# A change to a kernel

A Trainium2 kernel in raw Bass. Each change is traced through the code before it is run; then its result is given, and at the end why.

## The inputs

From the reference program:

~~~python
kernel_name = 'mk_macaron_d1_jaxref_r8_6ac093'
~~~

The reference program's inputs, by name, type and shape:

~~~text
L0_attn_x: float32 [1, 2048, 256]
L0_attn_ln1_w: float32 [256]
L0_attn_ln1_b: float32 [256]
L0_attn_ln2_w: float32 [256]
L0_attn_ln2_b: float32 [256]
L0_attn_time_decay: float32 [256]
L0_attn_time_first: float32 [256]
L0_attn_tmk: float32 [256]
L0_attn_tmv: float32 [256]
L0_attn_tmr: float32 [256]
L0_attn_Wk: float32 [256, 256]
L0_attn_Wv: float32 [256, 256]
L0_attn_Wr: float32 [256, 256]
L0_attn_Wo: float32 [256, 256]
L0_attn_cmk: float32 [256]
L0_attn_cmr: float32 [256]
L0_attn_Wck: float32 [1024, 256]
L0_attn_Wcv: float32 [256, 1024]
L0_attn_Wcr: float32 [256, 256]
L0_ffn_lut: float32 [16]
L0_ffn_gate_idx: int32 [688, 256]
L0_ffn_up_idx: int32 [688, 256]
L0_ffn_down_idx: int32 [256, 688]
~~~

## The kernel

This version passes the check below. Parts that the changes do not touch are left out, as marked.

~~~python
from contextlib import ExitStack
import concourse.bass as bass
from concourse import mybir
P = 128
F32 = mybir.dt.float32
F32R = mybir.dt.float32r
I32 = mybir.dt.int32
ALU = mybir.AluOpType
ACT = mybir.ActivationFunctionType
T, C, I, H = 2048, 256, 688, 1024
EPS = 1e-5
NEG_INF = -1e38
CT = 256
NC = T // CT
TT = CT // P
KC = C // P
W = TT * C
IP = 3
KI = 2 * IP
IPAD = KI * P
ILAST = I - (KI - 1) * P
KH = H // P
HP = KH // 2
HID = KH + 2
LUT = 16
PARAMS = ["ln1_w", "ln1_b", "ln2_w", "ln2_b", "time_decay", "time_first", "tmk", "tmv", "tmr", "cmk", "cmr"]
SQUARE = ["Wk", "Wv", "Wr", "Wo", "Wcr"]
LOOP0, LOOP1 = 4, NC
def need(eng, sem, value):
    if isinstance(value, int) and value <= 0:
        return
    eng.wait_ge(sem, value)
def upto(per, index, count):
    if isinstance(count, int) and count <= 0:
        return 0
    return per * (count - 1) + index + 1
def build(nc, x, params, lut, idx_gate, idx_up, idx_down, square, wck, wcv, out):
    with ExitStack() as ctx:
        def sb(name, shape, dt=F32):
            return ctx.enter_context(nc.sbuf_tensor(name, [P, *shape], dt))
        def sem(name):
            return ctx.enter_context(nc.semaphore(name))
        gu = [[ctx.enter_context(nc.psum_tensor(f"gu{i}{j}", [P, 2, CT], F32)) for j in range(2)] for i in range(2)]
        bankA = ctx.enter_context(nc.psum_tensor("bankA", [P, 2, CT], F32))
        bankB = ctx.enter_context(nc.psum_tensor("bankB", [P, 2, CT], F32))
        bankC = ctx.enter_context(nc.psum_tensor("bankC", [P, 2, CT], F32))
        bankT = ctx.enter_context(nc.psum_tensor("bankT", [P, 2, CT], F32))
# ... lines 48 to 67 left out
        hid = [sb(f"hid{s}", [HID, CT], F32R) for s in ("_hi", "_lo")]
        x1 = sb("x1", [TT, C])
        EARLY = len(SQUARE) * W + KC * H + KH * C + W
        with nc.sbuf_tensor("early", [P, EARLY], F32) as early:
# ... lines 72 to 79 left out
        rstd = sb("rstd", [4, TT])
        nbias = sb("nbias", [4, TT])
        warm = sb("warm", [TT])
        nmean = sb("nmean", [4, TT])
        veps2, scale2, shift2 = (sb(n, [2, TT]) for n in ("veps2", "scale2", "shift2"))
        DECODE = 2 * KC * I + KI * C + 2 * 8 * W
        region = sb("region", [DECODE])
        at = [0]
        def take(*shape):
            n = 1
            for s in shape:
                n *= s
            v = region[:, at[0]:at[0] + n]
            at[0] += n
            if len(shape) == 2:
                v = v.rearrange("p (a b) -> p a b", a=shape[0])
            if len(shape) == 3:
                v = v.rearrange("p (a b c) -> p a b c", a=shape[0], b=shape[1])
            return v
        idx_gu = take(2, KC, I).bitcast(I32)
        idx_dn = take(KI, C).bitcast(I32)
        leaves = [take(8, W), take(8, W)]
        bit0 = [z12_tok[:].rearrange("p a b -> p (a b)").bitcast(I32), early[:, len(SQUARE) * W:(len(SQUARE) + 1) * W].bitcast(I32)]
        mask = x1[:].rearrange("p a b -> p (a b)").bitcast(I32)
        end = at[0]
        at[0] = 0
        xn1 = take(KC, CT + 1)
        xn2 = take(KC, CT + 1)
        dx = take(KC, CT)
        xm = take(2, W)
        state = take(3, KC, CT + 1)
        ng = take(KC, CT)
        ex = take(4, KC, CT)
        er = take(KC, CT)
        kv_m = take(KC, CT)
        n1 = take(KC, CT)
        n2 = take(KC, CT)
        y = take(TT, C)
        x1k = take(TT, C)
        x2 = take(TT, C)
        x12 = take(TT, C)
        th = take(TT, C)
        x3 = take(TT, C)
        out_sb = take(TT, C)
        assert at[0] <= end
        raw_sq = [early[:, j * W:(j + 1) * W].rearrange("p (a b) -> p a b", a=KC) for j in range(len(SQUARE))]
        at_ck, at_cv = (len(SQUARE) + 1) * W, (len(SQUARE) + 1) * W + KC * H
# ... lines 127 to 130 left out
        s_x, s_out = sem("s_x"), sem("s_out")
        g_ident, g_clear, g_leaf, g_wlo, g_raw = (sem(f"g_{n}") for n in ("ident", "clear", "leaf", "wlo", "raw"))
        v_init, v_clear, v_lutd, v_bit, v_mask, v_sel, v_raw = (sem(f"v_{n}") for n in ("init", "clear", "lutd", "bit", "mask", "sel", "raw"))
        a_leaf, a_whi, a_dec, a_raw = (sem(f"a_{n}") for n in ("leaf", "whi", "dec", "raw"))
        v_st, v_mv = [[sem(f"v_{n}{k}") for k in range(4)] for n in ("st", "mv")]
        g_ve, g_pw, g_rs = [[sem(f"g_{n}{k}") for k in range(4)] for n in ("ve", "pw", "rs")]
# ... lines 137 to 158 left out
        def pcol(name, k):
            return par[:, PARAMS.index(name), k:k + 1]
        def flat(t):
            return t[:].rearrange("p a b -> p (a b)") if len(t.shape) == 3 else t
        def ck_bank(p):
            return gu[BANKS[TILES.index(("M", p))]][p % 2]
        TILES = [("M", 0), ("M", 1), ("M", 2), ("M", 3), ("A", 0), ("A", 1), ("A", 2), ("C", 0), ("C", 1), ("C", 2)]
        BANKS = [0, 0, 1, 1, 0, 1, 0, 1, 0, 1]
        SLOTS = [i % 2 for i in range(len(TILES))]
        PLACES = [1, 2, 3, 4, 0, 1, 2, 3, 4, 0]
        LAG = {"A": 0, "M": 2, "C": 2}
        def hid_at(stage, k):
            return 2 * PLACES[TILES.index((stage, k // 2))] + k % 2
        def hid_pair(tile):
            q = 2 * PLACES[TILES.index(tile)]
            return slice(q, q + 2)
        def last_user(slot_of, tile, it):
            i = TILES.index(tile)
            for back, js in ((0, range(i - 1, -1, -1)), (1, range(len(TILES) - 1, -1, -1))):
                for j in js:
                    c = it - back - LAG[TILES[j][0]]
                    there = 0 <= c < NC if isinstance(c, int) else True
                    if slot_of[j] == slot_of[i] and there:
                        return TILES[j], c
            return None
        product_of = {"A": v_h[0], "C": v_h[1], "M": v_h2}
        lo_of = {"A": g_hl[0], "C": g_hl[1], "M": g_h2l}
        def wait_slot(eng, slot_of, tile, it, sem_of):
            before = last_user(slot_of, tile, it)
            if before is not None:
                (stage, p), c = before
                need(eng, sem_of[stage], upto(HP if stage == "M" else IP, p, c + 1))
        slices = []
# ... lines 192 to 198 left out
        NSL = len(slices)
        ACT_LEAVES = 4
# ... lines 201 to 203 left out
        NRAW, NSQ = len(raws), len(SQUARE)
        BETWEEN = {4: 0, 6: 1, 8: 2}
        def two(t, cols):
            return t[:, 0:2 * cols].rearrange("p (k c) -> p k c", k=2)
        block = ctx.enter_context(nc.Block())
        @block.sync
        def _(sp):
            sp.dma_start(lutb[:], lut).then_inc(l_lut, 16)
            def load_x(a):
                need(sp, v_x1, a)
                sp.dma_start(x_in[:], x[bass.ds(a * CT, CT), :].rearrange("(t p) c -> p t c", p=P)).then_inc(s_x, 16)
            for p in range(IP):
                c0, c1 = p * 2 * P, min((p + 1) * 2 * P, I)
                for m, idx in enumerate((idx_gate, idx_up)):
                    sp.dma_start(idx_gu[:, m, :, c0:c1], idx[:, :, c0:c1]).then_inc(l_idx[p], 16)
                if p == 0:
                    load_x(0)
                    sp.dma_start(par[:], params).then_inc(l_par, 16)
            sp.wait_ge(g_clear, 1)
            sp.dma_start(idx_dn[:, 0:KI - 1], idx_down[0:(KI - 1) * P].rearrange("(k p) c -> p k c", p=P)).then_inc(l_dn, 16)
            sp.dma_start(idx_dn[0:ILAST, KI - 1], idx_down[(KI - 1) * P:I]).then_inc(l_dn, 16)
            for j in range(len(SQUARE)):
                sp.dma_start(raw_sq[j], square[:, j]).then_inc(l_raw, 16)
            for k in range(KC):
                sp.dma_start(raw_ck[k], wck[:, k]).then_inc(l_raw, 16)
            for k in range(KH // 2):
                sp.dma_start(raw_cv[k], wcv[:, 2 * k:2 * k + 2]).then_inc(l_raw, 16)
            def store(d):
                sp.wait_ge(v_out, d + 1)
                sp.dma_start(out[bass.ds(d * CT, CT), :].rearrange("(t p) c -> p t c", p=P), out_sb).then_inc(s_out, 16)
            for a in range(1, LOOP0):
                load_x(a)
            store(0)
            with sp.Fori(LOOP0, LOOP1) as it:
                load_x(it)
                store(it - 3)
            for d in range(NC - 3, NC):
                store(d)
            sp.wait_ge(s_out, 16 * NC)
        @block.tensor
        def _(pe):
            def product(parts, lo_waits, terms):
                for half in range(2):
                    if half == 1:
                        for s, v in lo_waits:
                            pe.wait_ge(s, v)
                    for n, (o, weight, acts, stationary) in enumerate(terms):
                        for w, x in (((0, 0), (1, 0)) if half == 0 else ((0, 1),)):
                            l, m = (weight[w], acts[x]) if stationary == "weight" else (acts[x], weight[w])
                            first = half == 0 and n == 0 and w == 0 and parts[0]
                            last = half == 1 and n == len(terms) - 1 and parts[1]
                            mm = pe.matmul(o, l, m, start=first, stop=last, skip_group_check=True)
                return mm
            def feat(bank, weight, cols, acts):
                return [(bank[:, i, :], [u[:, k, c0:c0 + P] for u in weight], [h[:, k, :] for h in acts], "weight")
                        for i, c0 in enumerate(cols) for k in range(KC)]
            def tok(bank, weight, acts, tiles):
                return [(bank[:, t, :], [u[:, kw, :] for u in weight], [h[:, ka, t * P:(t + 1) * P] for h in acts], "acts")
                        for kw, ka in tiles for t in range(TT)]
            def transposes(k, c, src, free_sem, free_count):
                pe.wait_ge(a_z[k], c + 1)
                need(pe, free_sem, free_count)
                for t in range(TT):
                    for f in range(KC):
                        mm = pe.transpose(bankT[:, f, t * P:(t + 1) * P], src[:, t, f * P:(f + 1) * P], ident[:])
                mm.then_inc(p_t[k], 1)
            def time_mix(b, j):
                bank, done, free_sem, count = (
                    (bankA, p_k, a_th, b),
                    (bankB, p_v, v_x1, b + 1),
                    (bankC, p_r, v_out, b - 1))[j]
                pe.wait_ge(a_xmh, upto(3, j, b + 1))
                need(pe, free_sem, count)
                product((True, True), [(v_xml, upto(3, j, b + 1))],
                        feat(bank, [w[:, j] for w in w_sq], (0, P), [h[:, j] for h in mix])).then_inc(done, 1)
            def cv(c, free_sem, count):
                pe.wait_ge(free_sem, count)
                for g in range(HP):
                    pe.wait_ge(a_h2h, upto(HP, g, c + 1))
                    mm = product((g == 0, g == HP - 1), [(g_h2l, upto(HP, g, c + 1))],
                                 tok(bankA, w_cv, hid, [(k, hid_at("M", k)) for k in (2 * g, 2 * g + 1)]))
                mm.then_inc(p_cv, 1)
            def gate_up(tile, c, it):
                s, p = "AC".index(tile[0]), tile[1]
                bank, z = gu[BANKS[TILES.index(tile)]], (z0, z3)[s]
                wait_slot(pe, BANKS, tile, it, product_of)
                for m, w in enumerate((w_gate, w_up)):
                    lo_waits = [(v_zl[(0, 3)[s]], c + 1)] if p == 0 and m == 0 else []
                    mm = product((True, True), lo_waits, feat(bank[m], w, (2 * p * P, (2 * p + 1) * P), z))
                mm.then_inc(p_gu[s], 1)
            def down(s, c, bank, pairs):
                for p in pairs:
                    pe.wait_ge(a_hh[s], upto(IP, p, c + 1))
                    mm = product((p == 0, p == IP - 1), [(g_hl[s], upto(IP, p, c + 1))],
                                 tok(bank, w_down, hid, [(k, hid_at("AC"[s], k)) for k in (2 * p, 2 * p + 1)]))
                if pairs[-1] == IP - 1:
                    mm.then_inc(p_dn[s], 1)
            def att_out(b, free_sem, count):
                pe.wait_ge(a_ath, b + 1)
                pe.wait_ge(free_sem, count)
                product((True, True), [(v_atl, b + 1)], tok(bankA, [w[:, 3] for w in w_sq], att, [(k, k) for k in range(KC)])
                        ).then_inc(p_wo, 1)
            def cr(c):
                pe.wait_ge(a_cmh, upto(2, 0, c + 1))
                pe.wait_ge(v_x2, c + 1)
                product((True, True), [(v_cml, upto(2, 0, c + 1))],
                        tok(bankA, [w[:, 4] for w in w_sq], [h[:, 0] for h in cmix], [(k, k) for k in range(KC)])
                        ).then_inc(p_cr, 1)
            def ck(c, g, it):
                if g == 0:
                    pe.wait_ge(a_cmh, upto(2, 1, c + 1))
                if g % 2 == 0:
                    wait_slot(pe, BANKS, ("M", g), it, product_of)
                product((True, True), [(v_cml, upto(2, 1, c + 1))] if g == 0 else [],
                        feat(ck_bank(g), w_ck, (2 * g * P, (2 * g + 1) * P), [h[:, 1] for h in cmix])).then_inc(p_ck, 1)
            def iteration(it, A, B, C_, D):
                a, b, c, d = it, it - 1, it - 2, it - 3
                if D:
                    pe.wait_ge(a_er, c + 1 if C_ else NC)
                    down(1, d, bankC, (0, 1))
                if D:
                    down(1, d, bankC, (2,))
                if B:
                    transposes(1, b, z12_tok, a_xn2, c + 1)
# ... lines 328 to 361 left out
                if A:
                    if B:
                        pe.wait_ge(v_n2, b + 1)
                    else:
                        pe.wait_ge(a_whi, NSL - 1)
                        pe.wait_ge(g_wlo, NSL - 1)
                    down(0, a, bankB, (0, 1))
                if C_:
                    pe.wait_ge(a_zh[3], c + 1)
                    gate_up(("C", 0), c, it)
                if A:
                    if A and not B:
                        pe.wait_ge(a_whi, NSL)
                        pe.wait_ge(g_wlo, NSL)
                    down(0, a, bankB, (2,))
                if B:
                    att_out(b, *((v_t3, c + 1) if C_ else (v_ng, b + 1)))
                if C_:
                    gate_up(("C", 1), c, it)
                    gate_up(("C", 2), c, it)
                if B:
                    transposes(2, b, z12_tok, *((v_zl[3], c + 1) if C_ else (v_zl[0], a + 1)))
            pe.wait_ge(g_ident, 2)
            iteration(0, True, False, False, False)
            iteration(1, True, True, False, False)
            iteration(2, True, True, True, False)
            iteration(3, True, True, True, True)
            with pe.Fori(LOOP0, LOOP1) as it:
                iteration(it, True, True, True, True)
            iteration(NC, False, True, True, True)
            iteration(NC + 1, False, False, True, True)
            iteration(NC + 2, False, False, False, True)
        @block.scalar
        def _(act):
            def split_hi(dst, src):
                return act.copy(dst, src)
            def decode(between, start):
                def leaves_of(n):
                    cols = slices[n][3]
                    act.wait_ge(v_bit, n + 1)
                    need(act, g_wlo, n - 1)
                    for j in range(ACT_LEAVES):
                        ins = act.activation(leaves[n % 2][:, j, 0:2 * cols], bit0[n % 2][:, 0:2 * cols], ACT.Identity,
                                             bias=lutb[:, 2 * j:2 * j + 1], scale=lutd[:, j:j + 1])
                    ins.then_inc(a_leaf, 1)
                def hi_of(n):
                    act.wait_ge(v_sel, 3 * (n + 1))
                    split_hi(slices[n][1], two(leaves[n % 2][:, 0], slices[n][3])).then_inc(a_whi, 1)
                leaves_of(0)
                start()
                leaves_of(1)
                for n in range(NSL):
                    hi_of(n)
                    if n + 2 < NSL:
                        leaves_of(n + 2)
                    if n + 1 in BETWEEN:
                        between(BETWEEN[n + 1])
            def split_raws():
                act.wait_ge(l_raw, 16 * NRAW)
                for raw, hi, _ in raws:
                    split_hi(hi, raw).then_inc(a_raw, 1)
            def normalise(k, c, dst, src, free):
                act.wait_ge(g_rs[k], c + 1)
                for s, v in free:
                    need(act, s, v)
                scale, shift = (rstd[:, k], nbias[:, k]) if k != 1 else (scale2[:, 1], shift2[:, 1])
                for t in range(TT):
                    ins = act.activation(dst[:, t, :], src[:, t, :], ACT.Identity, bias=shift[:, t:t + 1],
                                         scale=scale[:, t:t + 1])
                ins.then_inc(a_z[k], 1)
            def affine(k, c, xn, cy, done, wn, bn, free):
                for s, v in free:
                    need(act, s, v)
                act.copy(xn[:, :, 0:1], xn[:, :, CT:CT + 1]).then_inc(cy, 1)
                act.wait_ge(p_t[k], c + 1)
                act.wait_ge(cy, c + 1)
                for f in range(KC):
                    ins = act.activation(xn[:, f, 1:CT + 1], bankT[:, f, :], ACT.Identity, bias=pcol(bn, f), scale=pcol(wn, f))
                ins.then_inc(done, 1)
            def iteration(it, A, B, C_, D):
# ... lines 442 to 444 left out
                if D:
                    hidden_hi(("C", 2), d, [(p_dn[0], b + 1 if B else NC)])
                if B:
                    normalise(1, b, z12_tok, x1, [(p_t[2], c + 1)])
                if C_:
                    mix_hi(cmix, c, 0, 2, v_cm, a_cmh, p_cr, c)
# ... lines 451 to 456 left out
                if C_:
                    act.wait_ge(p_cr, c + 1)
                    need(act, v_x3, c)
                    act.activation(th, bankA[:], ACT.Tanh, scale=0.5).then_inc(a_th, 1)
                if C_:
                    relu(c, 0, it)
# ... lines 463 to 465 left out
                if C_:
                    relu(c, 1, it)
                    hidden_hi(("M", 0), c, free)
                if A:
                    act.wait_ge(p_t[0], a + 1)
# ... lines 471 to 474 left out
                if C_:
                    relu(c, 2, it)
                    hidden_hi(("M", 1), c, free)
                if B:
                    mix_hi(mix, b, 2, 3, v_xm, a_xmh, p_r, b)
                if C_:
                    relu(c, 3, it)
                    hidden_hi(("M", 2), c, free)
                    hidden_hi(("M", 3), c, free)
                if B:
                    act.activation(warm[:], mhalf[:], ACT.Exp)
# ... lines 486 to 498 left out
                    need(act, v_de, b)
                    act.activation(flat(er), flat(bankC), ACT.Exp, scale=-1.0).then_inc(a_er, 1)
                free = [(p_cv, c + 1)] if C_ else [(p_dn[0], a)]
                if A:
                    silu(("A", 0), a, it)
                    silu(("A", 1), a, it)
                    hidden_hi(("A", 0), a, [(p_dn[1], d + 1)])
                if C_:
                    normalise(3, c, z03_tok, x3, [(p_t[0], a + 1) if A else (p_t[3], c)])
                if A:
                    hidden_hi(("A", 1), a, free)
                    silu(("A", 2), a, it)
                if C_:
                    act.wait_ge(p_t[3], c + 1)
                    need(act, p_gu[1], upto(IP, IP - 1, c))
                    split_hi(z3[0][:], bankT[:]).then_inc(a_zh[3], 1)
                if A:
                    hidden_hi(("A", 2), a, free)
                if B:
                    act.wait_ge(v_at, b + 1)
                    need(act, p_wo, b)
                    split_hi(att[0][:], n1).then_inc(a_ath, 1)
                if C_:
                    silu(("C", 0), c, it)
                    hidden_hi(("C", 0), c, free)
                    silu(("C", 1), c, it)
                if B:
                    normalise(2, b, z12_tok, x2, [(p_t[1], b + 1)])
                if C_:
                    hidden_hi(("C", 1), c, free)
                    silu(("C", 2), c, it)
            def mix_hi(operand, c, j, per, ready, done, free_sem, count):
                act.wait_ge(ready, upto(per, j, c + 1))
                need(act, free_sem, count)
                split_hi(operand[0][:, j], xm3(j % 2)).then_inc(done, 1)
            def silu(tile, c, it):
                s, i = "AC".index(tile[0]), TILES.index(tile)
                act.wait_ge(p_gu[s], upto(IP, tile[1], c + 1))
                wait_slot(act, SLOTS, tile, it, product_of)
                act.activation(sil[:, SLOTS[i]], flat(gu[BANKS[i]][0]), ACT.Silu).then_inc(a_sil[s], 1)
            def relu(c, g, it):
                act.wait_ge(p_ck, upto(HP, g, c + 1))
                wait_slot(act, SLOTS, ("M", g), it, product_of)
                act.activation(sil[:, SLOTS[TILES.index(("M", g))]], flat(ck_bank(g)), ACT.Relu).then_inc(a_rl, 1)
            def hidden_hi(tile, c, free):
                stage, p = tile
                per, ready, done = {"A": (IP, v_h[0], a_hh[0]), "C": (IP, v_h[1], a_hh[1]), "M": (HP, v_h2, a_h2h)}[stage]
                act.wait_ge(ready, upto(per, p, c + 1))
                for fs, fv in free:
                    need(act, fs, fv)
                whole = hval[:, SLOTS[TILES.index(tile)]].rearrange("p (a b) -> p a b", a=2)
                split_hi(hid[0][:, hid_pair(tile)], whole).then_inc(done, 1)
            def xm3(j):
                return xm[:, j].rearrange("p (a b) -> p a b", a=2)
            act.wait_ge(l_par, 16)
            act.activation(wdec[:], par[:, PARAMS.index("time_decay"), :], ACT.Exp).then_inc(a_dec, 1)
            act.wait_ge(l_lut, 16)
            act.wait_ge(v_lutd, 1)
            def start():
                normalise(0, 0, z03_tok, x_in, [])
                act.wait_ge(p_t[0], 1)
                split_hi(z0[0][:], bankT[:]).then_inc(a_zh[0], 1)
            def between(p):
                silu(("A", p), 0, 0)
                hidden_hi(("A", p), 0, [])
            decode(between, start)
            split_raws()
            act.wait_ge(v_clear, 1)
            act.wait_ge(v_init, 3)
            iteration(1, True, True, False, False)
            iteration(2, True, True, True, False)
            iteration(3, True, True, True, True)
            with act.Fori(LOOP0, LOOP1) as it:
                iteration(it, True, True, True, True)
            iteration(NC, False, True, True, True)
            iteration(NC + 1, False, False, True, True)
            iteration(NC + 2, False, False, False, True)
        @block.vector
        def _(dve):
            def lo(dst, whole, hi):
                return dve.tensor_tensor(dst, whole, hi.bitcast(F32), ALU.subtract)
            def prologue():
                dve.wait_ge(l_lut, 16)
                dve.tensor_tensor(lutd[:], lutb[:, 1:LUT:2], lutb[:, 0:LUT:2], ALU.subtract).then_inc(v_lutd, 1)
                dve.wait_ge(g_ident, 2)
            def constants():
                dve.wait_ge(a_dec, 1)
                dve.tensor_scalar(wdec[:], wdec[:], -1.0, None, ALU.mult).then_inc(v_init, 1)
                dve.wait_ge(v_init, 1)
                dve.tensor_tensor(upw[:], wdec[:], par[:, PARAMS.index("time_first"), :], ALU.add).then_inc(v_init, 1)
                dve.wait_ge(v_init, 2)
                dve.tensor_scalar(nupw[:], upw[:], -1.0, None, ALU.mult).then_inc(v_init, 1)
            def decode(between, start):
                def bit(n):
                    idx, _, _, cols, loaded = slices[n]
                    dve.wait_ge(loaded, 32)
                    need(dve, a_leaf, n - 1)
                    need(dve, g_leaf, n - 1)
                    dve.tensor_scalar(two(bit0[n % 2], cols), idx, 1, None, ALU.bitwise_and).then_inc(v_bit, 1)
                bit(0)
                start()
                for n in range(NSL):
                    idx, _, _, cols, _ = slices[n]
                    if n + 1 < NSL:
                        bit(n + 1)
                    if n in BETWEEN:
                        between(BETWEEN[n])
                    tree = leaves[n % 2]
                    for lev in range(3):
                        m = 3 * n + lev
                        need(dve, v_sel, m)
                        dve.tensor_scalar(two(mask, cols), idx, 2 << lev, None, ALU.bitwise_and).then_inc(v_mask, 1)
                        dve.wait_ge(v_mask, m + 1)
                        if lev == 0:
                            dve.wait_ge(a_leaf, n + 1)
                            dve.wait_ge(g_leaf, n + 1)
                        st = 1 << lev
                        dve.copy_predicated(tree[:, 0:8:2 * st, 0:2 * cols],
                                            mask[:, 0:2 * cols].unsqueeze(1).to_broadcast([P, 4 >> lev, 2 * cols]),
                                            tree[:, st:8:2 * st, 0:2 * cols]).then_inc(v_sel, 1)
            def split_squares():
                for n, (raw, hi, lo_) in enumerate(raws[:NSQ]):
                    dve.wait_ge(a_raw, n + 1)
                    lo(lo_, raw, hi).then_inc(v_raw, 1)
            def residual(a):
                dve.wait_ge(p_dn[0], a + 1)
                need(dve, g_x1k, a)
                need(dve, a_z[1], a)
                dve.scalar_tensor_tensor(x1[:], bankB[:], 0.5, x_in[:], ALU.mult, ALU.add).then_inc(v_x1, 1)
            def clear():
                dve.wait_ge(a_whi, NSL)
                dve.wait_ge(g_wlo, NSL)
                dve.memset(xn1[:, :, CT:CT + 1], 0.0)
                dve.memset(xn2[:, :, CT:CT + 1], 0.0)
                dve.memset(state[:, 0, :, CT:CT + 1], NEG_INF)
                dve.memset(state[:, 1:3, :, CT:CT + 1], 0.0).then_inc(v_clear, 1)
                dve.wait_ge(v_clear, 1)
            def stats(k, c, src):
                for t in range(TT):
                    ins = dve.bn_stats(st6[:, k, t, :], src[:, t, :])
                ins.then_inc(v_st[k], 1)
                dve.wait_ge(g_ident, 2)
                dve.wait_ge(v_st[k], c + 1)
                need(dve, g_rs[k], c)
                for t in range(TT):
                    ins = dve.bn_aggr(mv[:, k, t, :], st6[:, k, t, :])
                ins.then_inc(v_mv[k], 1)
            def product(tile, c, it):
                s, i = "AC".index(tile[0]), TILES.index(tile)
                dve.wait_ge(a_sil[s], upto(IP, tile[1], c + 1))
                wait_slot(dve, SLOTS, tile, it, lo_of)
                dve.tensor_tensor(hval[:, SLOTS[i]], sil[:, SLOTS[i]], flat(gu[BANKS[i]][1]), ALU.mult).then_inc(v_h[s], 1)
            def relu_square(c, g, it):
                q = SLOTS[TILES.index(("M", g))]
                dve.wait_ge(a_rl, upto(HP, g, c + 1))
                wait_slot(dve, SLOTS, ("M", g), it, lo_of)
                dve.tensor_tensor(hval[:, q], sil[:, q], flat(ck_bank(g)), ALU.mult).then_inc(v_h2, 1)
            def wkv_state(b):
# ... lines 657 to 659 left out
                for f in range(KC):
                    ins = dve.tensor_tensor_scan(state[:, 0, f, 1:CT + 1], wdec[:, f:f + 1].to_broadcast([P, CT]), bankA[:, f, :],
                                                 state[:, 0, f, 0:1], ALU.add, ALU.max)
                ins.then_inc(v_pp, 1)
                dve.wait_ge(v_pp, b + 1)
                need(dve, a_re, 2 * b)
                for f in range(KC):
                    ins = dve.scalar_tensor_tensor(ng[:, f], state[:, 0, f, 0:CT], wdec[:, f:f + 1], bankA[:, f, :],
                                                   ALU.add, ALU.subtract)
                ins.then_inc(v_ng, 1)
            def wkv_scans(b):
                dve.wait_ge(a_ex, 2 * b + 1)
                dve.wait_ge(p_v, b + 1)
                need(dve, v_at, b)
                dve.tensor_tensor(kv_m, ex[:, 1], bankB[:], ALU.mult).then_inc(v_m, 1)
                dve.wait_ge(v_m, b + 1)
                for f in range(KC):
                    for j, add in ((1, kv_m[:, f]), (2, ex[:, 1, f])):
                        ins = dve.tensor_tensor_scan(state[:, j, f, 1:CT + 1], ex[:, 0, f], add, state[:, j, f, 0:1],
                                                     ALU.mult, ALU.add)
                ins.then_inc(v_ab, 1)
            def wkv_new(b):
                dve.wait_ge(a_ex, 2 * b + 2)
                need(dve, v_atl, b)
                need(dve, a_ath, b)
                dve.tensor_tensor(n2, ex[:, 3], bankB[:], ALU.mult).then_inc(v_n2, 1)
            def wkv_sums(b):
                dve.wait_ge(v_ab, b + 1)
                dve.tensor_tensor(n1, ex[:, 2], state[:, 1, :, 0:CT], ALU.mult).then_inc(v_n1, 1)
                dve.wait_ge(v_n1, b + 1)
                dve.tensor_tensor(n1, n1, n2, ALU.add).then_inc(v_n, 1)
            def wkv_sigmoid(b):
                dve.wait_ge(v_n, b + 1)
                dve.wait_ge(g_dn, b + 1)
                dve.wait_ge(a_er, b + 1)
                dve.scalar_tensor_tensor(n2, er, 1.0, kv_m, ALU.add, ALU.mult).then_inc(v_de, 1)
            def wkv_reciprocal(b, f):
                dve.wait_ge(v_de, b + 1)
                dve.reciprocal(kv_m[:, f], n2[:, f]).then_inc(v_rc, 1)
            def wkv_ratio(b):
                dve.wait_ge(v_rc, KC * (b + 1))
                dve.tensor_tensor(n1, n1, kv_m, ALU.mult).then_inc(v_at, 1)
            def mix_whole(src, j, name, free, done):
                for s, v in free:
                    need(dve, s, v)
                for f in range(KC):
                    ins = dve.scalar_tensor_tensor(xm[:, j % 2, f * CT:(f + 1) * CT], dx[:, f], pcol(name, f),
                                                   src[:, f, 0:CT], ALU.mult, ALU.add)
                ins.then_inc(done, 1)
            def mix_lo(operand, c, j, per, whole, hi, done):
                dve.wait_ge(whole, upto(per, j, c + 1))
                dve.wait_ge(hi, upto(per, j, c + 1))
                lo(operand[1][:, j], xm[:, j % 2].rearrange("p (a b) -> p a b", a=2), operand[0][:, j]).then_inc(done, 1)
            def cmix_whole(c, j):
                n = upto(3, 2 - j, c + 1)
                mix_whole(xn2, j, ("cmr", "cmk")[j], [(v_xml, n), (a_xmh, n)], v_cm)
            def tmix_whole(b, j):
                if j < 2:
                    free = [(v_cml, upto(2, j, b)), (a_cmh, upto(2, j, b))]
                else:
                    free = [(v_xml, upto(3, 0, b + 1)), (a_xmh, upto(3, 0, b + 1))]
                mix_whole(xn1, j, ("tmk", "tmv", "tmr")[j], free, v_xm)
            def iteration(it, A, B, C_, D):
                a, b, c, d = it, it - 1, it - 2, it - 3
                if D:
                    product(("C", 2), d, it - 1)
                if C_:
                    dve.wait_ge(a_xn2, c + 1)
# ... lines 728 to 737 left out
                if D:
                    dve.wait_ge(p_dn[1], d + 1)
                    need(dve, s_out, 16 * d)
                    dve.scalar_tensor_tensor(out_sb, bankC[:], 0.5, x3, ALU.mult, ALU.add).then_inc(v_out, 1)
                if B:
                    dve.wait_ge(a_xn1, b + 1)
# ... lines 744 to 770 left out
                if C_:
                    dve.wait_ge(p_cv, c + 1)
                    dve.scalar_tensor_tensor(th, th, 1.0, bankA[:], ALU.add, ALU.mult).then_inc(v_t3, 1)
                    dve.wait_ge(v_t3, c + 1)
                    dve.wait_ge(g_x12, c + 1)
                    need(dve, v_out, d + 1)
                    dve.scalar_tensor_tensor(x3, th, 0.5, x12, ALU.mult, ALU.add).then_inc(v_x3, 1)
                if A:
                    product(("A", 0), a, it)
                if C_:
                    dve.wait_ge(v_x3, c + 1)
# ... lines 782 to 785 left out
                if A:
                    product(("A", 1), a, it)
                if B:
                    wkv_reciprocal(b, 0)
                if A:
                    product(("A", 2), a, it)
                if C_:
                    dve.wait_ge(a_zh[3], c + 1)
                    lo(z3[1][:], bankT[:], z3[0][:]).then_inc(v_zl[3], 1)
                if B:
                    wkv_reciprocal(b, 1)
                    wkv_ratio(b)
                    dve.wait_ge(a_ath, b + 1)
                    lo(att[1][:], n1, att[0][:]).then_inc(v_atl, 1)
                if C_:
                    product(("C", 0), c, it)
                if A:
                    residual(a)
                if B:
                    dve.wait_ge(p_wo, b + 1)
                    dve.wait_ge(g_y, b + 1)
                    need(dve, g_x12, c + 1)
                    dve.tensor_tensor(x2, bankA[:], y, ALU.add).then_inc(v_x2, 1)
                    dve.wait_ge(v_x2, b + 1)
                    stats(2, b, x2)
                if A:
                    dve.wait_ge(v_x1, a + 1)
                    stats(1, a, x1)
                if C_:
                    product(("C", 1), c, it)
            prologue()
            constants()
            def start():
                dve.wait_ge(s_x, 16)
                stats(0, 0, x_in)
                dve.wait_ge(a_zh[0], 1)
                lo(z0[1][:], bankT[:], z0[0][:]).then_inc(v_zl[0], 1)
            decode(lambda p: product(("A", p), 0, 0), start)
            clear()
            split_squares()
            residual(0)
            dve.wait_ge(v_x1, 1)
            stats(1, 0, x1)
            iteration(1, True, True, False, False)
            iteration(2, True, True, True, False)
            iteration(3, True, True, True, True)
            with dve.Fori(LOOP0, LOOP1) as it:
                iteration(it, True, True, True, True)
            iteration(NC, False, True, True, True)
            iteration(NC + 1, False, False, True, True)
            iteration(NC + 2, False, False, False, True)
        @block.gpsimd
        def _(pool):
            def rsqrt(k, c):
                pool.wait_ge(v_mv[k], c + 1)
                need(pool, a_z[k], c)
                pool.tensor_tensor(veps[:, k], mv[:, k, :, 1], eps[:], ALU.add).then_inc(g_ve[k], 1)
                pool.tensor_tensor(nmean[:, k], mv[:, k, :, 0], minus[:], ALU.mult).then_inc(g_mr[k], 1)
                pool.wait_ge(g_ve[k], c + 1)
                pool.tensor_tensor(rstd[:, k], veps[:, k], mhalf[:], ALU.pow).then_inc(g_pw[k], 1)
                pool.wait_ge(g_pw[k], c + 1)
                pool.wait_ge(g_mr[k], c + 1)
                pool.tensor_tensor(nbias[:, k], nmean[:, k], rstd[:, k], ALU.mult).then_inc(g_rs[k], 1)
            def rsqrt_double(c):
                var, mean = mv[:, 1, :, 1], mv[:, 1, :, 0]
                pool.wait_ge(v_mv[1], c + 1)
                need(pool, a_z[1], c)
                need(pool, g_y, c)
                pool.tensor_tensor(veps2[:, 0], var, eps[:], ALU.add).then_inc(g_ve[1], 1)
                pool.tensor_tensor(nmean[:, 1], mean, minus[:], ALU.mult).then_inc(g_mr[1], 1)
                pool.wait_ge(g_ve[1], 3 * c + 1)
                pool.tensor_tensor(veps2[:, 1], veps2[:, 0], eps[:], ALU.mult).then_inc(g_ve[1], 1)
                pool.wait_ge(g_ve[1], 3 * c + 2)
                pool.tensor_tensor(veps2[:, 1], veps2[:, 1], var, ALU.add).then_inc(g_ve[1], 1)
                pool.wait_ge(g_ve[1], 3 * c + 3)
                pool.tensor_tensor(scale2[:], veps2[:], mhalf[:].unsqueeze(1).to_broadcast([P, 2, TT]), ALU.pow).then_inc(g_pw[1], 1)
                pool.wait_ge(g_pw[1], c + 1)
                pool.wait_ge(g_mr[1], c + 1)
                pool.tensor_tensor(shift2[:], scale2[:], nmean[:, 1:2].to_broadcast([P, 2, TT]), ALU.mult).then_inc(g_rs[1], 1)
            def hidden_lo(tile, c):
                stage, p = tile
                per, ready, done = {"A": (IP, a_hh[0], g_hl[0]), "C": (IP, a_hh[1], g_hl[1]), "M": (HP, a_h2h, g_h2l)}[stage]
                pool.wait_ge(ready, upto(per, p, c + 1))
                whole = hval[:, SLOTS[TILES.index(tile)]].rearrange("p (a b) -> p a b", a=2)
                pool.tensor_tensor(hid[1][:, hid_pair(tile)], whole, hid[0][:, hid_pair(tile)].bitcast(F32),
                                   ALU.subtract).then_inc(done, 1)
            def decode(between, start):
                def leaves_of(n):
                    cols = slices[n][3]
                    pool.wait_ge(v_bit, n + 1)
                    need(pool, a_whi, n - 1)
                    for j in range(ACT_LEAVES, 8):
                        ins = pool.tensor_scalar(leaves[n % 2][:, j, 0:2 * cols], bit0[n % 2][:, 0:2 * cols],
                                                 lutd[:, j:j + 1], lutb[:, 2 * j:2 * j + 1], ALU.mult, ALU.add)
                    ins.then_inc(g_leaf, 1)
                leaves_of(0)
                start()
                leaves_of(1)
                for n in range(NSL):
                    _, hi, lo_, cols, _ = slices[n]
                    pool.wait_ge(a_whi, n + 1)
                    pool.tensor_tensor(lo_, two(leaves[n % 2][:, 0], cols), hi.bitcast(F32), ALU.subtract).then_inc(g_wlo, 1)
                    if n + 2 < NSL:
                        leaves_of(n + 2)
                    if n + 1 in BETWEEN:
                        between(BETWEEN[n + 1])
            def split_rest():
                for n, (raw, hi, lo_) in enumerate(raws[NSQ:]):
                    pool.wait_ge(a_raw, NSQ + n + 1)
                    pool.tensor_tensor(lo_, raw, hi.bitcast(F32), ALU.subtract).then_inc(g_raw, 1)
            def iteration(it, A, B, C_, D):
                a, b, c, d = it, it - 1, it - 2, it - 3
                if D:
                    hidden_lo(("C", 2), d)
                if A:
                    rsqrt(0, a)
                if C_:
                    for g in range(HP):
                        hidden_lo(("M", g), c)
                if C_:
                    pool.wait_ge(v_x2, c + 1)
                    need(pool, v_x3, c)
                    pool.tensor_tensor(x12, x2, x1k, ALU.add).then_inc(g_x12, 1)
                if B:
                    before = c + 1 if isinstance(it, int) else pool.snap(c + 1)
                    pool.wait_ge(g_ident, 2)
                    need(pool, g_x12, before)
                    pool.tensor_scalar(x1k, x1[:], 1.0, 0.0, ALU.mult, ALU.add).then_inc(g_x1k, 1)
                    pool.wait_ge(g_ident, 2)
                    need(pool, v_x2, before)
                    for t in range(TT):
                        ins = pool.tensor_scalar(y[:, t], x1[:, t], scale2[:, 0, t:t + 1], shift2[:, 0, t:t + 1],
                                                 ALU.mult, ALU.add)
                    ins.then_inc(g_y, 1)
                    if B and not C_:
                        split_rest()
                    pool.wait_ge(v_ab, b + 1)
                    pool.wait_ge(a_ex, 2 * b + 2)
                    pool.tensor_tensor(kv_m, ex[:, 2], state[:, 2, :, 0:CT], ALU.mult).then_inc(g_d1, 1)
                    pool.wait_ge(g_d1, b + 1)
                    pool.tensor_tensor(kv_m, kv_m, ex[:, 3], ALU.add).then_inc(g_dn, 1)
                if C_:
                    rsqrt(3, c)
                if A:
                    hidden_lo(("A", 0), a)
                    hidden_lo(("A", 1), a)
                if A:
                    hidden_lo(("A", 2), a)
                if B:
                    rsqrt(2, b)
                if C_:
                    hidden_lo(("C", 0), c)
                if A:
                    rsqrt_double(a)
                if C_:
                    hidden_lo(("C", 1), c)
            idx_last = idx_dn[:, KI - 1, :]
            pool.memset(idx_last, 0).then_inc(g_clear, 1)
            for const, value in ((mhalf, -0.5), (eps, EPS), (minus, -1.0)):
                pool.memset(const[:], value)
            for w in (*w_gate, *w_up):
                pool.memset(w[:, :, I:IPAD].bitcast(F32), 0.0)
            pool.memset(ident[:], 0.0).then_inc(g_ident, 1)
            pool.wait_ge(g_ident, 1)
            pool.affine_select(out=ident[:], in_=ident[:], compare_op=ALU.not_equal, fill=1.0, base=0,
                               pattern=[[-1, P]], channel_multiplier=1).then_inc(g_ident, 1)
            pool.wait_ge(v_lutd, 1)
            pool.wait_ge(g_ident, 2)
            decode(lambda p: hidden_lo(("A", p), 0), lambda: rsqrt(0, 0))
            rsqrt_double(0)
            pool.wait_ge(v_clear, 1)
            iteration(1, True, True, False, False)
            iteration(2, True, True, True, False)
            iteration(3, True, True, True, True)
            with pool.Fori(LOOP0, LOOP1) as it:
                iteration(it, True, True, True, True)
            iteration(NC, False, True, True, True)
            iteration(NC + 1, False, False, True, True)
            iteration(NC + 2, False, False, False, True)
        return nc
def kernel(**inputs):
    import numpy as np
    import concourse.bacc as bacc
    from concourse.bass_utils import run_bass_kernel_spmd
    def tiles(w):
        r, c = w.shape
        return np.ascontiguousarray(w.reshape(r // P, P, c).transpose(1, 0, 2))
    def get(name):
        return np.asarray(inputs["L0_" + name])
    params = np.stack([get("attn_" + n) for n in PARAMS]).reshape(len(PARAMS), KC, P).transpose(2, 0, 1)
    arrays = {
        "in_x": get("attn_x").reshape(T, C),
# ... lines 978 to 987 left out
    args = [nc.dram_tensor(n, a.shape, mybir.dt.from_np(a.dtype), kind="ExternalInput").ap() for n, a in arrays.items()]
    out = nc.dram_tensor("out", (T, C), F32, kind="ExternalOutput").ap()
# ... lines 990 to 993 left out
~~~

## The check

Each version is built for the chip and then run in the instruction-level simulator with its race detector on. The run must end, and the outputs must be finite and agree with the reference within bounds. A version can fail by a data race, a semaphore race, a deadlock, NaN or inf, wrong values, a read of memory that it has not written, or a refusal by the build. The simulator fills memory that was never written with NaN and refuses most reads of bytes that still belong to an earlier tile.

## Change 1, to the kernel above

~~~diff
--- before.py
+++ after.py
@@ -100,7 +100,7 @@
         idx_dn = take(KI, C).bitcast(I32)
         leaves = [take(8, W), take(8, W)]
         bit0 = [z12_tok[:].rearrange("p a b -> p (a b)").bitcast(I32), early[:, len(SQUARE) * W:(len(SQUARE) + 1) * W].bitcast(I32)]
-        mask = x1[:].rearrange("p a b -> p (a b)").bitcast(I32)
+        mask = [bank[:].rearrange("p a b -> p (a b)").bitcast(I32) for bank in (x1, bankA, bankC)]
         end = at[0]
         at[0] = 0
         xn1 = take(KC, CT + 1)
@@ -395,7 +395,7 @@
         def _(act):
             def split_hi(dst, src):
                 return act.copy(dst, src)
-            def decode(between, start):
+            def decode(before, after):
                 def leaves_of(n):
                     cols = slices[n][3]
                     act.wait_ge(v_bit, n + 1)
@@ -408,14 +408,17 @@
                     act.wait_ge(v_sel, 3 * (n + 1))
                     split_hi(slices[n][1], two(leaves[n % 2][:, 0], slices[n][3])).then_inc(a_whi, 1)
                 leaves_of(0)
-                start()
+                before()
                 leaves_of(1)
+                after()
                 for n in range(NSL):
                     hi_of(n)
+                    if n in BETWEEN:
+                        hidden_hi(("A", BETWEEN[n]), 0, [])
+                    if n + 1 in BETWEEN:
+                        silu(("A", BETWEEN[n + 1]), 0, 0)
                     if n + 2 < NSL:
                         leaves_of(n + 2)
-                    if n + 1 in BETWEEN:
-                        between(BETWEEN[n + 1])
             def split_raws():
                 act.wait_ge(l_raw, 16 * NRAW)
                 for raw, hi, _ in raws:
@@ -554,14 +557,12 @@
             act.activation(wdec[:], par[:, PARAMS.index("time_decay"), :], ACT.Exp).then_inc(a_dec, 1)
             act.wait_ge(l_lut, 16)
             act.wait_ge(v_lutd, 1)
-            def start():
+            def before():
                 normalise(0, 0, z03_tok, x_in, [])
+            def after():
                 act.wait_ge(p_t[0], 1)
                 split_hi(z0[0][:], bankT[:]).then_inc(a_zh[0], 1)
-            def between(p):
-                silu(("A", p), 0, 0)
-                hidden_hi(("A", p), 0, [])
-            decode(between, start)
+            decode(before, after)
             split_raws()
             act.wait_ge(v_clear, 1)
             act.wait_ge(v_init, 3)
@@ -588,7 +589,7 @@
                 dve.tensor_tensor(upw[:], wdec[:], par[:, PARAMS.index("time_first"), :], ALU.add).then_inc(v_init, 1)
                 dve.wait_ge(v_init, 2)
                 dve.tensor_scalar(nupw[:], upw[:], -1.0, None, ALU.mult).then_inc(v_init, 1)
-            def decode(between, start):
+            def decode(before, after):
                 def bit(n):
                     idx, _, _, cols, loaded = slices[n]
                     dve.wait_ge(loaded, 32)
@@ -596,26 +597,28 @@
                     need(dve, g_leaf, n - 1)
                     dve.tensor_scalar(two(bit0[n % 2], cols), idx, 1, None, ALU.bitwise_and).then_inc(v_bit, 1)
                 bit(0)
-                start()
+                before()
                 for n in range(NSL):
                     idx, _, _, cols, _ = slices[n]
+                    need(dve, v_sel, 3 * n)
+                    for lev in range(3):
+                        dve.tensor_scalar(two(mask[lev], cols), idx, 2 << lev, None, ALU.bitwise_and).then_inc(v_mask, 1)
                     if n + 1 < NSL:
                         bit(n + 1)
-                    if n in BETWEEN:
-                        between(BETWEEN[n])
                     tree = leaves[n % 2]
+                    dve.wait_ge(a_leaf, n + 1)
+                    dve.wait_ge(g_leaf, n + 1)
                     for lev in range(3):
-                        m = 3 * n + lev
-                        need(dve, v_sel, m)
-                        dve.tensor_scalar(two(mask, cols), idx, 2 << lev, None, ALU.bitwise_and).then_inc(v_mask, 1)
-                        dve.wait_ge(v_mask, m + 1)
-                        if lev == 0:
-                            dve.wait_ge(a_leaf, n + 1)
-                            dve.wait_ge(g_leaf, n + 1)
+                        dve.wait_ge(v_mask, 3 * n + lev + 1)
+                        need(dve, v_sel, 3 * n + lev)
                         st = 1 << lev
                         dve.copy_predicated(tree[:, 0:8:2 * st, 0:2 * cols],
-                                            mask[:, 0:2 * cols].unsqueeze(1).to_broadcast([P, 4 >> lev, 2 * cols]),
+                                            mask[lev][:, 0:2 * cols].unsqueeze(1).to_broadcast([P, 4 >> lev, 2 * cols]),
                                             tree[:, st:8:2 * st, 0:2 * cols]).then_inc(v_sel, 1)
+                    if n == 0:
+                        after()
+                    if n in BETWEEN:
+                        product(("A", BETWEEN[n]), 0, 0)
             def split_squares():
                 for n, (raw, hi, lo_) in enumerate(raws[:NSQ]):
                     dve.wait_ge(a_raw, n + 1)
@@ -815,12 +818,13 @@
                     product(("C", 1), c, it)
             prologue()
             constants()
-            def start():
+            def before():
                 dve.wait_ge(s_x, 16)
                 stats(0, 0, x_in)
+            def after():
                 dve.wait_ge(a_zh[0], 1)
                 lo(z0[1][:], bankT[:], z0[0][:]).then_inc(v_zl[0], 1)
-            decode(lambda p: product(("A", p), 0, 0), start)
+            decode(before, after)
             clear()
             split_squares()
             residual(0)
@@ -869,7 +873,7 @@
                 whole = hval[:, SLOTS[TILES.index(tile)]].rearrange("p (a b) -> p a b", a=2)
                 pool.tensor_tensor(hid[1][:, hid_pair(tile)], whole, hid[0][:, hid_pair(tile)].bitcast(F32),
                                    ALU.subtract).then_inc(done, 1)
-            def decode(between, start):
+            def decode():
                 def leaves_of(n):
                     cols = slices[n][3]
                     pool.wait_ge(v_bit, n + 1)
@@ -879,7 +883,7 @@
                                                  lutd[:, j:j + 1], lutb[:, 2 * j:2 * j + 1], ALU.mult, ALU.add)
                     ins.then_inc(g_leaf, 1)
                 leaves_of(0)
-                start()
+                rsqrt(0, 0)
                 leaves_of(1)
                 for n in range(NSL):
                     _, hi, lo_, cols, _ = slices[n]
@@ -887,8 +891,8 @@
                     pool.tensor_tensor(lo_, two(leaves[n % 2][:, 0], cols), hi.bitcast(F32), ALU.subtract).then_inc(g_wlo, 1)
                     if n + 2 < NSL:
                         leaves_of(n + 2)
-                    if n + 1 in BETWEEN:
-                        between(BETWEEN[n + 1])
+                    if n in BETWEEN:
+                        hidden_lo(("A", BETWEEN[n]), 0)
             def split_rest():
                 for n, (raw, hi, lo_) in enumerate(raws[NSQ:]):
                     pool.wait_ge(a_raw, NSQ + n + 1)
@@ -951,7 +955,7 @@
                                pattern=[[-1, P]], channel_multiplier=1).then_inc(g_ident, 1)
             pool.wait_ge(v_lutd, 1)
             pool.wait_ge(g_ident, 2)
-            decode(lambda p: hidden_lo(("A", p), 0), lambda: rsqrt(0, 0))
+            decode()
             rsqrt_double(0)
             pool.wait_ge(v_clear, 1)
             iteration(1, True, True, False, False)
~~~

### Trace

1. The hunks in order.
 - `mask` becomes a list of three int32 views over x1 (SBUF), bankA and bankC (PSUM), each [P, 512].
 - ACT `decode(before, after)`: the bankT split moves behind `leaves_of(1)`. `between` is divided: silu at n+1 in BETWEEN and now before `leaves_of(n+2)`, hidden_hi at n in BETWEEN. Semaphores a_leaf, a_whi, a_sil, a_hh, a_zh.
 - ACT closures: `start` and `between` become `before` and `after`.
 - DVE `decode`: three mask writes per slice before `bit(n+1)`, then three copy_predicated. `after` runs at the end of n=0, and products come after the tree. Semaphores v_mask, v_sel, v_bit, v_h, v_zl.
 - DVE closures: the stats stay before the loop, while the z0 low part goes to `after`.
 - Pool `decode()`: rsqrt is inlined, and hidden_lo runs at n in BETWEEN instead of n+1.

2. Names and shapes. `bank[:].rearrange("p a b -> p (a b)")` needs three dims: x1 is [P,2,256] and the banks are [P,2,CT] with CT=256. Each view is 512 int32, or 2 KiB, exactly one bank. Both uses are now indexed, `two(mask[lev], cols)` and `mask[lev][:, 0:2 * cols]`. `hidden_hi`, `silu` and the DVE `product` are defined before the calls execute. No printed `between` or `start` reference remains.

3. Is a mask in PSUM legal? The writer is a VectorE tensor_scalar with an int32 output. The Trainium skill's PSUM page permits VectorE writes of 4-byte dtypes and warns that at most one tensor input may come from PSUM. In copy_predicated only the mask is in PSUM; `tree[:, st:8:2*st, ...]` and the output are SBUF. The tensor_scalar input is idx in SBUF. GpSimd never reads a mask. The broadcast is a zero step in a later dim, so partitions still come from dim 0. The skill does not give a separate rule for a PSUM predicate, so a small build risk remains.

4. Does anything else use bankA or bankC during decode? The PE writers are time_mix, cv, att_out and cr on bankA, time_mix j=2 and `down(1, ...)` on bankC. All sit under B, C_ or D or in lines left out of `iteration`. In the printed iteration 0 (A only), transposes go to bankT, gate_up to gu, and down to bankB. Before its final down in iteration 0, PE has `pe.wait_ge(a_whi, NSL)`. The last a_whi follows `act.wait_ge(v_sel, 3 * (n + 1))`, which covers the last readers of mask[1] and mask[2]. Every later PE write is therefore ordered behind the mask reads. ACT and DVE readers of those banks come later still.

5. The slices themselves are left out, but the DMA pieces (three gate/up pairs and six down blocks) and BETWEEN's keys suggest nine, NSL=9. The ordering arguments below use that count for numbers only.

6. Mask hazards, n=0. `need(v_sel, 0)` is empty. Three writes bring v_mask to 3. Then bit(1) issues, and copy lev 0 waits v_mask 1, lev 1 waits v_mask 2 and v_sel 1, lev 2 waits v_mask 3 and v_sel 2. At n=4 the masks wait v_sel 12, so all copies of slice 3 have read their masks. At n=8 they wait v_sel 24, and the copies wait v_mask 25, 26, 27. Read-after-write, write-after-read and tree level order are all held by semaphores.

7. Can v_mask be met by a wrong increment? All increments come from VectorE, whose queue is strict FIFO by the Trainium skill, and each mask has its own buffer. Value 3n+1 names the lev 0 write, because 3n were already complete: the earlier copies waited on them. One producer leaves no alternative increment.

8. Is idx loaded before the masks read it? `dve.wait_ge(loaded, 32)` stands in bit(n), which precedes the masks of n in the stream: bit(0) before the loop, bit(n+1) inside trip n. The read is covered.

9. Startup ring. DVE: bit(0) gives v_bit 1, then stats gives v_mv[0]=1, then masks, bit(1) gives v_bit 2, then waits a_leaf 1 and g_leaf 1. ACT: leaves_of(0), normalise waits g_rs[0] 1. Pool: leaves_of(0) waits v_bit 1, then rsqrt waits v_mv[0]. Both run leaves_of(1) on v_bit 2, which DVE posts without needing either. ACT `after` waits p_t[0] from the transpose fed by a_z[0]; DVE `after` waits a_zh[0]. Does ACT need v_sel before a_zh[0]? No: hi_of(0) comes after. The ring opens.

10. Middle trip, n=3 and 4. ACT n=3: hi_of(3) on v_sel 12 gives a_whi 4, then silu(A,0) waits p_gu[0] 1. Could the earlier silu block something PE needs? The waits before the gate_up of A in iteration 0 are left out. a_whi is 4 at this point, as it was before the change. Pool reaches g_wlo 4 on a_whi 4. Its preceding leaves_of(4) needs v_bit 5 from DVE trip 3, whose leaves_of(3) came in trip 1. v_zl[0] was posted at DVE trip 0. Nothing that silu needs waits on leaves_of(5).
 DVE n=4: bit(5) needs a_leaf 4 and g_leaf 4; the copies need a_leaf 5, issued in ACT trip 2. v_sel reaches 15, then product(A,0) waits a_sil 1. ACT n=4: hi_of(4) on v_sel 15, hidden_hi(A,0) waits v_h 1, then leaves_of(6) waits v_bit 7 from DVE trip 5. DVE trip 5 needs a_leaf 6, which leaves_of(5) gave in ACT trip 3. No cycle appears.

11. Pool n=4: g_wlo 5 on a_whi 5, leaves_of(6) on v_bit 7, then hidden_lo(A,0) on a_hh 1, already posted before ACT's leaves_of(6). ACT's leaves_of(6) needs g_wlo 5, which precedes Pool's hidden_lo. The two orders agree.

12. Last trips. ACT n=5: a_whi 6, silu(A,1); DVE n=6: tree, then product(A,1) on a_sil 2; ACT n=6: hidden_hi(A,1). ACT n=7: silu(A,2) uses slot 0 and waits v_h[0] 1. Its gate_up reuses gu bank 0 and also waits v_h[0] 1, posted in DVE trip 4. DVE n=8: product(A,2) waits a_sil 3 and g_hl[0] 1, the latter from Pool trip 4. ACT n=8: hi_of(8), hidden_hi(A,2) on v_h 3. Pool n=8 posts g_wlo 9, then hidden_lo(A,2). All three tiles are emitted on each engine.

13. Buffer reuse after the reorder. leaves[n%2] is rewritten by ACT leaves_of(n+2) behind `need(act, g_wlo, n + 1)` and by Pool behind `need(pool, a_whi, n + 1)`; both follow ACT's read of column 0, and g_wlo also follows Pool's. The other leaves are read by copies that precede v_sel 3(n+1), hence a_whi. bit0 keeps its waits. hval slot 0 is overwritten only after g_hl 1, itself after a_hh 1. x1 is rewritten by residual(0) after `clear()` waits a_whi NSL, so its mask readers are done.

14. Removed waits: `between` before the tree only carried the product's own waits, which moved with it. bankT stays untouched between the transpose and DVE's `lo`: the printed PE transposes wait on a_z of later stages, and those come after the decode in ACT's stream. Values are the same masks and the same selections, so numerics do not change.

15. Forecast: no fault is met. The riskiest new access is PE's first write of bankA and bankC against the predicate reads, closed by `pe.wait_ge(a_whi, NSL)` through v_sel. What remains is an unprinted build rule on a PSUM predicate and the left-out PE lines.

Verdict before the run: it passes the check (chance of passing: 88 in 100).

### Result

The version passed the check.

## Why change 1 passed

A near version failed with a data race:

~~~text
PsumBankConflict: PSUM bank conflict (core 0): PE WRITE(bankB) and the earlier DVE WRITE(bankB) both use PSUM bank 5, partitions 0-31, and nothing orders them: the earlier instruction is DVE instruction #70 and engine PE is only synchronized with DVE instructions through #68.
Prior Instruction I-3407 : DVE TensorScalarPtr out=[dt.int32@bankB_set:[[512, 128], [1, 512]]] in=[dt.int32@region_set+3776:[[12480, 128], [1, 512]], 4] op0=AluOpType.bitwise_and reverse0=False op1=AluOpType.bypass reverse1=False apply_transpose=False is_tensor_scalar_addr=False is_scalar_tensor_tensor=False is_tensor_tensor_scan=False negate_second_output=False  update:S[v_mask]++1
[cut]
~~~

From that version to this one:

~~~diff
--- before.py
+++ after.py
@@ -101,5 +101,5 @@
         leaves = [take(8, W), take(8, W)]
         bit0 = [z12_tok[:].rearrange("p a b -> p (a b)").bitcast(I32), early[:, len(SQUARE) * W:(len(SQUARE) + 1) * W].bitcast(I32)]
-        mask = [bank[:].rearrange("p a b -> p (a b)").bitcast(I32) for bank in (bankA, bankB, bankC)]
+        mask = [bank[:].rearrange("p a b -> p (a b)").bitcast(I32) for bank in (x1, bankA, bankC)]
         end = at[0]
         at[0] = 0
~~~

The deciding line is `mask = [... for bank in (x1, bankA, bankC)]`. The masks of a slice may be written only into memory whose use by any other engine is ordered against those mask accesses.

bankB fails that. PE's iteration 0 runs `down(0, a, bankB, (0, 1))` after waiting for a_whi and g_wlo only to `NSL - 1`, since the last down slice is awaited later with `NSL`. The a_whi count NSL-1 follows `act.wait_ge(v_sel, 3 * (n + 1))` for slice NSL-2, so it orders nothing of the last slice's mask writes. The near version put the second mask in bankB. Its message names that pair: PE WRITE(bankB) against a DVE `bitwise_and` with scalar 4, which is `2 << lev` at lev 1, ordered only through DVE #68 while the write is #70.

Here bankB is left out. x1 is next written by `residual(0)`, on DVE after `clear()` waits a_whi NSL. The printed PE users of bankA and bankC belong to B, C_ or D work, in a later iteration than the `pe.wait_ge(a_whi, NSL)` before the last down of iteration 0.

The rule, two engines on one PSUM bank and quadrant must be ordered, is the Trainium skill's PSUM page and the message.

The trace in hindsight. The forecast was right. Step 4 decided it: it lists bankB as the bank of `down` in iteration 0 and places bankA and bankC behind `a_whi, NSL`, though it passes over the earlier `NSL - 1` wait that makes bankB unsafe. Its bankA and bankC reading also rests partly on left-out lines of `iteration`.

Step 5 guesses NSL=9 from the DMA pieces; the slices are not printed, so the trips of steps 6 and 10 to 12 rest on that guess. Step 10 leaves the gate_up waits of iteration 0 unseen.

No printed line makes a step false. The pass settles the doubt of steps 3 and 15 about a PSUM predicate for the build and simulator; the chip is not run.

To carry over. When scratch moves into a PSUM bank, find each other engine's first later access of that bank, read or write, and check that its wait covers the last scratch access, not one slice short of it.
